# A change to a kernel

A Trainium2 kernel in raw Bass. Each change is traced through the code before it is run; then its result is given, and at the end why.

## The inputs

From the reference program:

~~~python
kernel_name = 'mk_flamingo_gated_d1_seqx_r2_0bf9e9'
~~~

The reference program's inputs, by name, type and shape:

~~~text
x: float32 [16, 256, 1024]
ctx_512: float32 [16, 256, 256]
g_xattn: float32 [1]
g_ffn: float32 [1]
L0_ffn_w_cls: float32 [64, 1024]
L0_ffn_bias: float32 [64]
L0_ffn_w_gate_up: float32 [32, 1024, 1024]
L0_ffn_w_down: float32 [32, 512, 1024]
~~~

## The kernel

This version passes the check below. Parts that the changes do not touch are left out, as marked.

~~~python
from contextlib import ExitStack
import concourse.bass as bass
from concourse import mybir
F32 = mybir.dt.float32
F16 = mybir.dt.float16
I32 = mybir.dt.int32
U32 = mybir.dt.uint32
ALU = mybir.AluOpType
ACT = mybir.ActivationFunctionType
AXX = mybir.AxisListType.X
P = 128
D = 32
G = 4
KV = 8
NH = G * KV
S = 256
T2 = S // P
H = NH * D
KB = H // P
NROUTED = 32
NALL = 64
TOPK = 8
CAP = 512
CT = CAP // P
UP_COLUMNS = {1: P, 2: 7 * P // 4, 3: 3 * P, 4: CAP}
# ... lines 26 to 30 left out
XS_SCALE = 64.0
C_SCALE = 16.0
W_SCALE = 256.0
A_SCALE = 32.0
# ... lines 35 to 40 stand in the diff
HALF = 1024
BLOCK_ORDER = (1, 2, 3, 0)
Y_BANK = (4, 0, 2, 4)
FREE = 2
Y_FREE = 8
LATE_BATCHES = 4
class Tally:
    def __init__(self, engine, sem, base=0):
        self.engine, self.sem, self.base, self.n = engine, sem, base, 0
    def add(self, instruction):
        instruction.then_inc(self.sem, 1)
        self.n += 1
        return self.base + self.n
    def wait(self, value=None):
        self.engine.wait_ge(self.sem, self.base + self.n if value is None else value)
    def close(self, steps):
        assert self.n == steps, (self.n, steps)
def gated_block_kernel(nc, x, ctx_512, g_xattn, g_ffn, w_cls, bias, w_gate_up, w_down, out, nb=16, ne=NROUTED):
    ntok = nb * S
    nq = ne + 1
    cut = nb - LATE_BATCHES
    x_v = x.rearrange("b (t p) h -> b p t h", p=P)
    c_v = ctx_512.rearrange("b (t p) h -> b p t h", p=P)
    o_v = out.rearrange("b (t p) h -> b p t h", p=P)
# ... lines 65 to 73 stand in the diff
        stack = [whole]
        def sb(name, shape, dt=F32):
            return stack[-1].enter_context(nc.sbuf_tensor(name, shape, dt))
        def sem(name):
            return whole.enter_context(nc.semaphore(name))
        psum = whole.enter_context(nc.psum_tensor("psum", [P, 8, 512], F32))
        ident = sb("ident", [P, P], F16)
        spare = sb("spare", [P, 5])
        filled = sb("filled", [1, NROUTED + 1], I32)
# ... lines 83 to 88 stand in the diff
        stack.append(first)
        x1 = sb("x1", [P, T2, H])
        xq = sb("xq", [P, T2, H])
        qf = sb("qf", [P, 2, 2, S])
        qh = sb("qh", [P, 2, 4, S], F16)
# ... lines 94 to 105 left out
        xs = sb("xs", [P, T2, 2, H], F16)
# ... lines 107 to 122 left out
        tg_ff = sb("tg_ff", [P, 1])
        bias_b = sb("bias_b", [P, NALL])
# ... lines 125 to 133 stand in the diff
        lexp = sb("lexp", [P, T2, NALL])
        lsum = sb("lsum", [P, T2])
        lrec = sb("lrec", [P, T2])
# ... lines 137 to 144 stand in the diff
        wsum = sb("wsum", [P, T2, 1])
        wzero = sb("wzero", [P, T2, 1])
        wrec = sb("wrec", [P, T2, 1])
        wfac = sb("wfac", [P, T2, 1])
        wtree = sb("wtree", [P, 2 * T2, NROUTED // 2])
        wpair = sb("wpair", [P, T2, 2])
        wroot = sb("wroot", [P, T2, 1])
        coef = sb("coef", [P, T2, NROUTED])
# ... lines 153 to 161 stand in the diff
        dest0 = sb("dest0", [P, 2, T2], I32)
        entry0 = sb("entry0", [P, 2, T2, 2], I32)
        wcraw = at[0:NALL, 0].rearrange("p h d -> p (h d)")
        wcpair = prob[0:NALL, 0, :].bitcast(F16).rearrange("p (u h) -> p u h", u=2)
# ... lines 166 to 181 stand in the diff
        ps_o = psum[:, 6, :].rearrange("p (t g d) -> p t g d", t=T2, g=G)
        X_BANK = (5, 7)
        ps_x = [psum[:, k, :] for k in X_BANK]
        ps_w16 = psum[:, 4, :].bitcast(F16)
        ps_x16 = [psum[:, k, :].bitcast(F16) for k in X_BANK]
        ps_gu = psum[:, 0:4, :].rearrange("p (r h) n -> p r h n", r=2)
        ps_g16 = [psum[:, 6, :].bitcast(F16), psum[:, 7, :].bitcast(F16)]
        ps_early16 = [psum[:, 0, :].bitcast(F16), psum[:, 1, :].bitcast(F16)]
# ... lines 190 to 195 left out
        x2_out, pairs_out = sem("x2_out"), sem("pairs_out")
        lists_set = sem("lists_set")
        lists_out = [sem("lists_out0"), sem("lists_out1")]
# ... lines 199 to 201 left out
        gathered = sem("gathered")
        first_in = [sem(f"first_in{c}") for c in range(CT)]
# ... lines 204 to 209 stand in the diff
        pool_order = sem("pool_order")
# ... lines 211 to 218 left out
        qlo_ready = sem("qlo_ready")
        khi_ready = sem("khi_ready")
        kd_ready = sem("kd_ready")
        x_full = sem("x_full")
# ... lines 223 to 233 left out
        mask_ready = sem("mask_ready")
        entry_ready = sem("entry_ready")
        list_ready = sem("list_ready")
# ... lines 237 to 244 left out
        y_full, y_free = sem("y_full"), sem("y_free")
        def on(b, lag):
            return not isinstance(b, int) or 0 <= b + lag < nb
        def at_step(b, n):
            return isinstance(b, int) and b == n
# ... lines 250 to 292 left out
        def early(b):
            return isinstance(b, int) and b >= nb
        def on_pool(b):
            return not (isinstance(b, int) and b >= nb - 3)
        def apart(b):
            return isinstance(b, int) and b >= nb - 2
        def is_first(b):
            return isinstance(b, int) and b == 0
# ... lines 301 to 309 left out
        def weights_of(e):
            return 0 if is_first(e) else e - 1
        def first_wait(eng):
            for c in range(CT):
                eng.wait_ge(first_in[c], 16)
        block = whole.enter_context(nc.Block())
        @block.sync
        def _(sp):
# ... lines 318 to 355 left out
            def maxima_rows(b, par, hf):
# ... lines 357 to 359 left out
                for part in range(2):
                    sp.dma_start(qs[96 + part:97 + part, par, hs:hs + NH // 2, :],
                                 mrow[16 * part:16 * part + 16, hf, :]).then_inc(mrow_in[hf], 16)
# ... lines 363 to 366 left out
            def store_x2(b):
                sp.wait_ge(x2_ready, b + 1)
# ... lines 369 to 375 stand in the diff
                    sp.wait_ge(x_full, of_r(b - 1, "L"))
                sp.dma_start_transpose(xt[:, t].rearrange("p a k s -> p (a k) s"),
                                       xs[:, t].rearrange("p a h -> p (a h)")).then_inc(xt_in[t], 16)
# ... lines 379 to 385 left out
            def step(b, par):
                if at_step(b, nb - 1):
                    for half_out in lists_out:
                        sp.wait_ge(half_out, 8 * T2 * TOPK * cut)
                    get_gslots(0, 0)
                    sp.dma_start(slots[:, 0], lists_v[0]).then_inc(slots_in[0], 16)
# ... lines 392 to 409 left out
                if on(b, 0):
# ... lines 411 to 416 stand in the diff
                    load_r(b)
# ... lines 418 to 442 left out
            def weights(e, i):
# ... lines 444 to 448 left out
                if i < FB:
                    for h in range(2):
                        sp.dma_start(wraw[:, i, h * HALF:(h + 1) * HALF].rearrange("p (k f) -> p k f", k=KB),
                                     gu_v[weights_of(e)][:, :, h, i * P:(i + 1) * P]).then_inc(w_in[i], 16)
                else:
                    for h in range(2):
                        sp.dma_start(wraw[:, i, h * 1024:(h + 1) * 1024].rearrange("p (k f) -> p k f", k=FB // 2),
                                     dn_v[weights_of(e)][:, 2 * h:2 * h + 2, (i - FB) * 512:(i - FB + 1) * 512]).then_inc(w_in[i], 16)
            def get_gslots(e, par):
                if isinstance(e, int) and e == 2:
                    first_wait(sp)
                elif not (isinstance(e, int) and e < 2):
                    sp.wait_ge(gathered, 16 * CT * (e - 2))
# ... lines 462 to 465 left out
            def step2(e, par, last):
# ... lines 467 to 472 stand in the diff
                    get_gslots(1, 1)
                    sp.dma_start(slots[:, 1], lists_v[1]).then_inc(slots_in[1], 16)
                    for half_out in lists_out:
                        sp.wait_ge(half_out, 8 * T2 * TOPK * nb)
# ... lines 477 to 487 left out
            sp.wait_ge(added, 16 * CT * nq)
        @block.gpsimd
        def _(pool):
            def const(ins):
                ins.then_inc(pool_order, 1)
                pool_n[0] += 1
                pool.wait_ge(pool_order, pool_n[0])
            pool_n = [0]
            const(pool.iota(empty[:], pattern=[[0, (NROUTED + 1) * CT], [0, 2]], base=int(NO_SLOT), channel_multiplier=0))
            pool.memset(ident[:], 0.0).then_inc(consts, 1)
            pool.wait_ge(consts, 1)
            const(pool.affine_select(out=ident[:], in_=ident[:], compare_op=ALU.not_equal, fill=1.0, base=0,
                                     pattern=[[-1, P]], channel_multiplier=1))
            const(pool.memset(ones[:], 1.0))
            const(pool.memset(identf[:], 0.0))
            const(pool.affine_select(out=identf[:], in_=identf[:], compare_op=ALU.not_equal, fill=1.0, base=0,
                                     pattern=[[-1, P]], channel_multiplier=1))
# ... lines 505 to 517 stand in the diff
            const(pool.memset(kd[:, :, :, 96:], 0.0))
            const(pool.memset(kd[:, :, :, 96:98], M_SCALE))
            pool.memset(half[:], -0.5).then_inc(consts, 1)
            pool.wait_ge(consts, 2)
            chain = const
# ... lines 523 to 529 left out
            def low_q(b, k):
                taken, n = q_taken(b, f"Q{k}")
                pool.wait_ge(taken, n)
                pool.tensor_tensor(ql[:, k // 2, 2 * (k % 2):2 * (k % 2) + 2], qf[:, k % 2],
                                   qh[:, k // 2, 2 * (k % 2):2 * (k % 2) + 2], ALU.subtract).then_inc(qlo_ready, 1)
            def max_pairs(b, hf):
# ... lines 536 to 538 left out
                chain(pool.tensor_scalar(mneg[:], mx[:, :, hf * 16:hf * 16 + 16], -1.0 / M_SCALE, None, ALU.mult))
                chain(pool.tensor_copy(mpair[:, hf, :, 0, :], mneg[:]))
                pool.tensor_tensor(mpair[:, hf, :, 1, :], mneg[:], mpair[:, hf, :, 0, :], ALU.subtract).then_inc(mpair_ready, 1)
            def factors(b):
# ... lines 543 to 548 stand in the diff
                for half_e in (8, 4, 2):
                    chain(pool.tensor_tensor(wtree[:, :, 0:half_e], wtree[:, :, 0:half_e], wtree[:, :, half_e:2 * half_e], ALU.add))
                chain(pool.tensor_tensor(wpair[:].rearrange("p t a -> p (t a)").unsqueeze(2), wtree[:, :, 0:1], wtree[:, :, 1:2], ALU.add))
                chain(pool.tensor_tensor(wsum[:], wpair[:, :, 0:1], wpair[:, :, 1:2], ALU.add))
                chain(pool.tensor_scalar(wsum[:], wsum[:], ROUTE_EPS, None, ALU.add))
                chain(pool.tensor_tensor(wroot[:, :, 0], wsum[:, :, 0], half[:], ALU.pow))
                chain(pool.tensor_tensor(wrec[:], wroot[:], wroot[:], ALU.mult))
                chain(pool.tensor_tensor(wzero[:], wpair[:, :, 1:2], wrec[:], ALU.mult))
# ... lines 557 to 583 stand in the diff
                pool.wait_ge(entry_ready, b + 1)
                if after is not None:
                    pool.wait_ge(v_full, after)
                for n in range(first, last):
                    pool.indirect_dma_start(
                        out=lists, out_offset=bass.IndirectOffsetOnAxis(ap=dest[:, par, n:n + 1].bitcast(U32), axis=0),
                        in_=entry[:, par, n, :], in_offset=None, bounds_check=(NROUTED + 1) * CAP - 1,
                        oob_is_err=False).then_inc(lists_out[par], 16)
            def scatter_first(b):
                pool.wait_ge(first_ready, b - nb + 3)
                for t in range(T2):
                    pool.indirect_dma_start(
                        out=lists, out_offset=bass.IndirectOffsetOnAxis(ap=dest0[:, b % 2, t:t + 1].bitcast(U32), axis=0),
                        in_=entry0[:, b % 2, t, :], in_offset=None, bounds_check=(NROUTED + 1) * CAP - 1,
                        oob_is_err=False).then_inc(first_out, 16)
# ... lines 599 to 604 stand in the diff
            def gather_rows(e, par):
# ... lines 606 to 631 stand in the diff
                    if kv == 5 and on(b, 1):
                        max_pairs(b + 1, 0)
                    if kv in Q_SLOT and on(b, 2):
                        low_q(b + 2, Q_SLOT[kv])
# ... lines 636 to 650 stand in the diff
                        scatter(b - 3, 1 - par, first, first + share[kv], 8 * b + kv - 2)
# ... lines 652 to 655 left out
            n0 = pool_n[0]
            def carry_wait(n):
# ... lines 658 to 671 stand in the diff
            def add(e, par, last):
                pool.wait_ge(slots_in[par], 8 * e + 16 if par == 0 else 8 * (e + 1))
                if not is_first(e):
                    pool.wait_ge(added, 16 * CT * e)
                for i, c in enumerate(BLOCK_ORDER):
                    pool.wait_ge(y_free, 8 * e + 2 * (i + 1) + Y_FREE)
                    carry_wait((CT + 1) * e + i + 2 - (max(0, e + 3 - nq) if isinstance(e, int) else 0))
                    pool.indirect_dma_start(
                        out=o_rows, out_offset=bass.IndirectOffsetOnAxis(ap=slots[:, par, c, 0:1].bitcast(U32), axis=0),
                        in_=ys[:, par, c, :], in_offset=None, bounds_check=ntok - 1, oob_is_err=False,
                        compute_op=ALU.add).then_inc(added, 16)
# ... lines 683 to 696 left out
        def _(act):
# ... lines 698 to 731 left out
            def q_stack(b, k):
# ... lines 733 to 738 left out
                rows = ps_x[x].rearrange("p (k s) -> p k s", k=2)
# ... lines 740 to 747 left out
            def router_exp(b):
                act.wait_ge(lneg_ready, b + 1)
                for t in range(T2):
                    act.activation(lexp[:, t], lg[:, t], ACT.Exp, bias=lneg[:, t:t + 1],
                                   scale=1.0 / (XS_SCALE * W_SCALE)).then_inc(lexp_ready, 1)
            def exps(b, kv, tt):
# ... lines 754 to 756 left out
                for pr in range(2):
                    act.wait_ge(t_full, 32 * b + 4 * kv + 2 * tt + pr + 1)
                    act.activation(prob[:, u, 512 * pr:512 * pr + 512], ps_t[:, pr], ACT.Exp,
                                   scale=1.0 / (XS_SCALE * C_SCALE * float(D) ** 0.5)).then_inc(t_free, 1)
# ... lines 761 to 766 left out
            def gu_hi(e, j, h):
# ... lines 768 to 771 left out
                act.activation(wgu[:, j, h, 0], wraw[:, j, h * HALF:(h + 1) * HALF], ACT.Copy,
                               scale=W_SCALE).then_inc(wgu_hi, 1)
            def dn_hi(e, n2):
# ... lines 775 to 777 left out
                act.activation(wdn[:, n2, 0], wraw[:, FB + n2], ACT.Copy, scale=W_SCALE).then_inc(wdn_hi, 1)
            def silu(e, j):
# ... lines 780 to 782 left out
                act.activation(sg[:, j % 2], ps_gu[:, j % 2, 0], ACT.Silu, scale=1.0 / (XS_SCALE * W_SCALE)).then_inc(sg_ready, 1)
# ... lines 784 to 789 left out
            def y_out(e, par, i, n2):
                c = BLOCK_ORDER[i]
# ... lines 792 to 799 stand in the diff
                        exps(b, kv, 0)
# ... lines 801 to 856 left out
            def take_second(u):
                c, part = u // 2, u % 2
# ... lines 859 to 906 left out
        def _(dve):
            setup = Tally(dve, dve_order)
            def link(ins, tally):
                tally.add(ins)
                tally.wait()
# ... lines 912 to 925 left out
            def carry_wait(tally):
                tally.add(dve.memset(spare[:, 0:1], 0.0))
# ... lines 928 to 930 left out
            def norm_var(which, tally):
# ... lines 932 to 936 left out
                scale = XS_SCALE ** -2
# ... lines 938 to 965 left out
            def residual(b, tally):
# ... lines 967 to 971 left out
                dve.scalar_tensor_tensor(out=x2[:].rearrange("p t h -> p (t h)"), in0=at[:].rearrange("p t h d -> p (t h d)"),
                                         scalar=tg_at[:], in1=xr[:].rearrange("p t h -> p (t h)"),
                                         op0=ALU.mult, op1=ALU.add).then_inc(x2_ready, 1)
# ... lines 975 to 977 left out
            def low_x(b, t):
                dve.wait_ge(xhi_ready, 4 * b + 2 * t + 2)
                dve.tensor_tensor(xs[:, t, 1], xn[:, t], xs[:, t, 0], ALU.subtract).then_inc(xs_ready, 1)
            def bc(ap, shape):
                return ap.to_broadcast(shape)
            def router_a(b, tally):
                x = x_bank("L", step_r(b, "L"))
                dve.wait_ge(x_full, of_r(b, "L"))
                dve.tensor_reduce(lg[:], ps_x[x][:, 0:2 * T2 * NALL].rearrange("p (t a e) -> p t e a", t=T2, a=2),
                                  AXX, ALU.add).then_inc(x_free[x], 1)
                dve.wait_ge(x_free[x], before("L", step_r(b, "L")) + 1)
                link(dve.tensor_reduce(lmax[:], lg[:], AXX, ALU.max), tally)
# ... lines 990 to 997 stand in the diff
                link(dve.tensor_tensor(biased[:], score[:], bc(bias_b[:].unsqueeze(1), [P, T2, NALL]), ALU.add), tally)
                carry_wait(tally)
                for t in range(T2):
# ... lines 1001 to 1018 stand in the diff
                tally.add(dve.tensor_reduce(wzero[:, :, 0], wsel[:, :, NROUTED:], AXX, ALU.add))
                tally.wait()
                link(dve.tensor_scalar(wsum[:], wsum[:], ROUTE_EPS, None, ALU.add), tally)
                link(dve.reciprocal(wrec[:], wsum[:]), tally)
                link(dve.tensor_tensor(wzero[:], wzero[:], wrec[:], ALU.mult), tally)
# ... lines 1024 to 1030 stand in the diff
                px = ps_x[x][:, 0:3 * NROUTED].rearrange("p (t e) -> p t e", t=3)
                link(dve.tensor_tensor(pos[:], px[:, 0:2], bc(carry[:].unsqueeze(1), [P, T2, NROUTED]), ALU.add), tally)
                dve.tensor_tensor(carry[:], px[:, 2], carry[:], ALU.add).then_inc(x_free[x], 1)
                tally.wait()
# ... lines 1035 to 1082 stand in the diff
                return orders(3) + own(3) * (b - 3)
            def gu_lo(e, j, h):
                dve.wait_ge(wgu_hi, 2 * FB * e + 2 * j + h + 1)
                dve.scalar_tensor_tensor(out=wgu[:, j, h, 1], in0=wraw[:, j, h * HALF:(h + 1) * HALF], scalar=W_SCALE,
                                         in1=wgu[:, j, h, 0], op0=ALU.mult, op1=ALU.subtract).then_inc(wgu_lo, 1)
            def dn_lo(e, n2):
                dve.wait_ge(wdn_hi, 2 * e + n2 + 1)
                dve.scalar_tensor_tensor(out=wdn[:, n2, 1], in0=wraw[:, FB + n2], scalar=W_SCALE, in1=wdn[:, n2, 0],
                                         op0=ALU.mult, op1=ALU.subtract).then_inc(wdn_lo, 1)
            def take_t(e, u):
                c, part = u // 2, u % 2
                dve.wait_ge(gt_full, 8 * e + u + 1)
                dve.tensor_copy(xgt[:, part, :, c * P:(c + 1) * P],
                                (ps_early16 if is_first(e) else ps_g16)[u % 2].rearrange("p (k t) -> p k t", k=KB)).then_inc(gt_free, 1)
            def gate_up(e, j):
# ... lines 1098 to 1102 left out
                dve.scalar_tensor_tensor(out=a32[:, j % 2], in0=ps_gu[:, j % 2, 1],
                                         scalar=A_SCALE / (XS_SCALE * W_SCALE), in1=sg[:, j % 2],
                                         op0=ALU.mult, op1=ALU.mult).then_inc(a32_ready, 1)
# ... lines 1106 to 1109 left out
            def step(b, par):
                tally = Tally(dve, dve_order, orders(b))
                def scored(kv, t):
                    if kv == 0 and on(b, 0):
                        maxima(b, KV - 1, t)
                    if kv > 0 and on(b, 1):
# ... lines 1116 to 1124 stand in the diff
                        stats_x(b - 1, 0, tally)
                    if kv == 4 and on(b, 2):
# ... lines 1127 to 1143 left out
                        gate_up(0, 2)
                    if kv == 7 and on(b, -2):
# ... lines 1146 to 1151 stand in the diff
                    if kv < 3 and on(b, -1):
                        heads_out(b - 1, kv + KV - 3, tally)
# ... lines 1154 to 1157 left out
                        norm_var(0, tally)
                    if kv == 1 and on(b, 2):
# ... lines 1160 to 1165 stand in the diff
                        router_rows()
                    if kv == 1 and at_step(b, nb):
# ... lines 1168 to 1236 left out
        def _(pe):
            pe.wait_ge(consts, 2)
            def router_rows():
                pe.wait_ge(setup_act, 2)
                pe.wait_ge(setup_dve, 3)
                for u in range(2):
                    if u:
                        pe.wait_ge(setup_dve, 4)
                    for k in range(KB):
                        mm = pe.transpose(ps_w16[:, k * NALL:(k + 1) * NALL], wcpair[:, u, k * P:(k + 1) * P], ident[0:NALL, 0:NALL])
# ... lines 1247 to 1262 left out
            def m_transpose(b, hf):
                pe.wait_ge(mpair_ready, 2 * b + hf + 1)
                px = take_bank(f"M{hf}", step_p(b, f"M{hf}"))
                for t in range(T2):
                    mm = pe.transpose(px[0:32, t * P:(t + 1) * P], mpair[:, hf, t].rearrange("p a h -> p (a h)"), ident[:])
                mm.then_inc(x_full, 1)
            def scores(b, par, kv, t):
# ... lines 1270 to 1273 left out
                for pr in range(2):
# ... lines 1275 to 1277 left out
                    for i in range(2):
                        h = head(kv, 2 * pr + i)
                        mm = pe.matmul(ps_s[:, pr, i * S:(i + 1) * S], qs[0:96, par, h, t * P:(t + 1) * P],
# ... lines 1281 to 1292 left out
            def values(b, par, kv, u):
# ... lines 1294 to 1300 left out
                for tt in range(2):
                    for i in range(2):
                        g = 2 * u + i
                        mm = pe.matmul(ps_v[VW * i:VW * (i + 1), u, :], vf[:, par, tt, kv, :],
# ... lines 1305 to 1307 left out
            def o_transpose(b, kv):
# ... lines 1309 to 1312 left out
                for t in range(T2):
                    for u in range(G // 2):
                        mm = pe.transpose(ps_o[:, t, 2 * u:2 * u + 2, :].rearrange("p g d -> p (g d)"),
                                          ot[:, kv % 2, u, t * P:(t + 1) * P], identf[:])
                mm.then_inc(o_full, 1)
            def logits(b):
                take_bank("L", b + 2)
                px = ps_x[x_bank("L", b + 2)]
                for t in range(T2):
                    pe.wait_ge(xt_in[t], 16 * (b + 1))
                    for part in range(2):
                        for k in range(KB):
                            mm = pe.matmul(px[:, t * 2 * NALL:(t + 1) * 2 * NALL], xt[:, t, part, k, :],
# ... lines 1326 to 1339 left out
            def t_rows(e, u, skipped=0):
                c, part = u // 2, u % 2
# ... lines 1342 to 1345 left out
                elif u == 0:
# ... lines 1347 to 1353 stand in the diff
                    if kv == 0 and on(b, 0):
# ... lines 1355 to 1397 left out
            def up_half(n, s, w, nt, h):
                pe.wait_ge(wgu_lo, 2 * n + h + 1)
                for k in range(KB):
                    for a, c in TERMS:
                        mm = pe.matmul(ps_gu[:, s, h, 0:UP_COLUMNS[nt]], w[:, a, k, :], xgt[:, c, k, 0:UP_COLUMNS[nt]],
# ... lines 1403 to 1421 left out
            def down_part(c, n2, k):
                i = BLOCK_ORDER.index(c)
                w = wdn[:, n2].rearrange("p a (k h) -> p a k h", k=FB)
                for a, o in ((0, 0), (1, 0), (0, 1)):
                    mm = pe.matmul(psum[:, Y_BANK[i] + n2, :], apair[:, o, k, c * P:(c + 1) * P], w[:, a, k, :],
# ... lines 1427 to 1524 left out
~~~

## The check

Each version is built for the chip and then run in the instruction-level simulator with its race detector on. The run must end, and the outputs must be finite and agree with the reference within bounds. A version can fail by a data race, a semaphore race, a deadlock, NaN or inf, wrong values, a read of memory that it has not written, or a refusal by the build. The simulator fills memory that was never written with NaN and refuses most reads of bytes that still belong to an earlier tile.

## Change 1, to the kernel above

~~~diff
--- before.py
+++ after.py
@@ -35,6 +35,7 @@
 M_SCALE = 32768.0
 VW = 2 * D
 NO_SLOT = float(1 << 20)
+XW = 2 * H + 2 * NROUTED
 FILLS = ["M1", "Q0", "L", "Q1", "M0", "Q2", "C", "Q3"]
 Q_SLOT = {3: 0, 4: 1, 6: 2}
 CHUNKS = FB + 2
@@ -65,9 +66,10 @@
     o_rows = out.rearrange("b s h -> (b s) h")
     gu_v = w_gate_up.rearrange("e (k p) (h f) -> e p k h f", p=P, h=2)
     dn_v = w_down.rearrange("e (k p) h -> e p k h", p=P)
-    pairs = nc.dram_tensor("pairs", [ntok, 2 * H], F16).ap()
+    pairs = nc.dram_tensor("pairs", [ntok, XW // 2], I32).ap()
     lists = nc.dram_tensor("lists", [(NROUTED + 1) * CAP, 2], I32).ap()
-    pairs_v = pairs.rearrange("(b t p) h -> b p t h", p=P, t=T2)
+    pairs_v = pairs[:, 0:H].rearrange("(b t p) h -> b p t h", p=P, t=T2)
+    coefs_v = pairs[:, H:XW // 2].rearrange("(b t p) h -> b p t h", p=P, t=T2)
     lists_v = lists.rearrange("(e c p) w -> e p c w", p=P, c=CT)
     lists_all = lists.rearrange("(p a) w -> p (a w)", p=P)
     with ExitStack() as whole:
@@ -83,6 +85,7 @@
         before_cut = sb("before_cut", [1, 1])
         nothing = sb("nothing", [P, 1])
         xgt = sb("xgt", [P, 2, KB, CAP], F16)
+        cexp = sb("cexp", [P, 2, CT, 1])
         gslots = sb("gslots", [P, 2, CT, 2], I32)
         slots = sb("slots", [P, 2, CT, 2], I32)
         first = ExitStack()
@@ -125,9 +128,7 @@
         identf = sb("identf", [P, P])
         tri = sb("tri", [P, P], F16)
         ones = sb("ones", [P, P], F16)
-        iota_e = sb("iota_e", [P, NROUTED])
         slot0 = sb("slot0", [P, NROUTED])
-        token = sb("token", [P, T2, TOPK])
         lg = sb("lg", [P, T2, NALL])
         lmax = sb("lmax", [P, T2])
         lneg = sb("lneg", [P, T2])
@@ -137,8 +138,6 @@
         score = sb("score", [P, T2, NALL])
         biased = sb("biased", [P, T2, NALL])
         top = sb("top", [P, T2, TOPK])
-        topi = sb("topi", [P, T2, TOPK], U32)
-        topf = sb("topf", [P, T2, TOPK])
         left = sb("left", [P, T2, NALL])
         mask = sb("mask", [P, T2, NALL], F16)
         wsel = sb("wsel", [P, T2, NALL])
@@ -153,9 +152,8 @@
         pos = sb("pos", [P, T2, NROUTED])
         place = sb("place", [P, T2, NROUTED])
         carry = sb("carry", [P, NROUTED])
-        hot = sb("hot", [P, T2, TOPK, NROUTED])
-        pick = sb("pick", [P, 2, T2, TOPK, NROUTED])
-        picked = sb("picked", [P, 2, T2 * TOPK])
+        key = sb("key", [P, T2, NROUTED])
+        keyed = sb("keyed", [P, 2, T2, TOPK])
         dest = sb("dest", [P, 2, T2 * TOPK], I32)
         entry = sb("entry", [P, 2, T2 * TOPK, 2], I32)
         spot0 = sb("spot0", [P, 2, T2])
@@ -166,16 +164,17 @@
         empty = sb("empty", [P, (NROUTED + 1) * CT, 2], I32)
         stack.pop()
         first.close()
-        xg = sb("xg", [P, CT, 2, H], F16)
+        xg = sb("xg", [P, CT, XW], F16)
         wraw = sb("wraw", [P, CHUNKS, 2048])
         wgu = sb("wgu", [P, FB, 2, 2, HALF], F16)
         sg = sb("sg", [P, 2, CAP])
         a32 = sb("a32", [P, 2, CAP])
-        sb("gap_a", [P, 512])
+        sb("gap_a", [P, 384])
         apair = sb("apair", [P, 2, FB, CAP], F16)
         sb("gap_b", [P, 1024])
         wdn = sb("wdn", [P, 2, 2, 2048], F16)
         ys = sb("ys", [P, 2, CT, H])
+        xgc = xg[:, :, 2 * H:XW].bitcast(F32)
         ps_s = psum[:, 0:2, :]
         ps_t = psum[:, 2:4, :]
         ps_v = psum[:, 4, :].rearrange("p (u s) -> p u s", u=G // 2)
@@ -204,6 +203,7 @@
         filled_set = sem("filled_set")
         xg_clear = sem("xg_clear")
         none_set = sem("none_set")
+        coef_ready, coefs_out, coef_set = sem("coef_ready"), sem("coefs_out"), sem("coef_set")
         added = sem("added")
         consts = sem("consts")
         dve_order = sem("dve_order")
@@ -369,7 +369,10 @@
                 sp.dma_start(o_v[b], x2[:]).then_inc(x2_out, 16)
             def store_pairs(b):
                 sp.wait_ge(xs_ready, 2 * b + 2)
-                sp.dma_start(pairs_v[b], xs[:].rearrange("p t a h -> p t (a h)")).then_inc(pairs_out, 16)
+                sp.dma_start(pairs_v[b], xs[:].rearrange("p t a h -> p t (a h)").bitcast(I32)).then_inc(pairs_out, 16)
+            def store_coefs(b):
+                sp.wait_ge(coef_ready, b + 1)
+                sp.dma_start(coefs_v[b], coef[:].bitcast(I32)).then_inc(coefs_out, 16)
             def turn_x(b, t):
                 sp.wait_ge(xs_ready, 2 * b + t + 1)
                 if b > 0 and t == 0:
@@ -411,6 +414,8 @@
                     maxima_rows(b, par, 1)
                 if on(b, -1):
                     store_x2(b - 1)
+                if on(b, -3) and b <= nb:
+                    store_coefs(b - 3)
                 if on(b, 1) and not at_step(b, -1):
                     load_v(b + 1, 1 - par)
                 if on(b, 0):
@@ -467,6 +472,8 @@
                 if is_first(e):
                     for i in range(CHUNKS):
                         weights(1, i)
+                        if i in (1, 2):
+                            store_coefs(nb - 3 + i)
                     for half_out in lists_out:
                         sp.wait_ge(half_out, 8 * T2 * TOPK * (nb - 2))
                     sp.wait_ge(first_out, 2 * 16 * T2)
@@ -505,13 +512,12 @@
             const(pool.memset(vf[:, :, :, :, D:], 1.0))
             const(pool.affine_select(out=tri[:], in_=ones[:], compare_op=ALU.is_gt, fill=0.0, base=0,
                                      pattern=[[1, P]], channel_multiplier=-1))
-            const(pool.iota(iota_e[:], pattern=[[1, NROUTED]], base=0, channel_multiplier=0,
-                            allow_small_or_imprecise_dtypes=True))
+            const(pool.memset(entry[:], 0))
+            const(pool.memset(entry0[:], 0))
+            const(pool.iota(entry0[:, :, :, 0], pattern=[[S, 2], [P, T2]], base=(nb - 2) * S, channel_multiplier=1))
             const(pool.iota(slot0[:], pattern=[[CAP, NROUTED]], base=CAP - int(NO_SLOT), channel_multiplier=0,
                             allow_small_or_imprecise_dtypes=True))
             const(pool.memset(slot0[:, 0:1], -NO_SLOT))
-            const(pool.iota(token[:], pattern=[[P, T2], [0, TOPK]], base=0, channel_multiplier=1,
-                            allow_small_or_imprecise_dtypes=True))
             const(pool.memset(half[:], -0.5))
             const(pool.memset(spare[:, 3:4], 0.0))
             const(pool.memset(carry[:], 0.0))
@@ -543,6 +549,8 @@
                 pool.wait_ge(mask_ready, b + 1)
                 if b == 0:
                     pool.wait_ge(setup_dve, 2)
+                else:
+                    pool.wait_ge(coefs_out, 16 * b)
                 chain(pool.tensor_tensor(wsel[:], score[:], mask[:], ALU.mult))
                 parts = wsel[:].rearrange("p t (a e) -> p (t a) e", a=2)
                 chain(pool.tensor_tensor(wtree[:], parts[:, :, 0:16], parts[:, :, 16:32], ALU.add))
@@ -557,27 +565,14 @@
                 chain(pool.tensor_scalar(wzero[:], wzero[:], ROUTE_SCALE, 1.0, ALU.mult, ALU.add))
                 chain(pool.tensor_tensor(wfac[:], wzero[:], wrec[:], ALU.mult))
                 chain(pool.tensor_tensor(wfac[:, :, 0], wfac[:, :, 0], tg_ff[:].to_broadcast([P, T2]), ALU.mult))
-                chain(pool.tensor_tensor(coef[:], wsel[:, :, 0:NROUTED], wfac[:].to_broadcast([P, T2, NROUTED]), ALU.mult))
-            def picks(b, part):
-                sums = pick[:].rearrange("p w t k e -> p (w t k) e")
-                picked_t = picked[:].rearrange("p w n -> p (w n)").unsqueeze(2)
-                if part == 0:
-                    pool.wait_ge(list_ready, b + 1)
-                    for w, src in ((0, place), (1, coef)):
-                        chain(pool.tensor_tensor(pick[:, w], hot[:], src[:].unsqueeze(2).to_broadcast([P, T2, TOPK, NROUTED]),
-                                                 ALU.mult))
-                    return
-                for half_e in (16, 8, 4, 2):
-                    chain(pool.tensor_tensor(sums[:, :, 0:half_e], sums[:, :, 0:half_e], sums[:, :, half_e:2 * half_e], ALU.add))
-                chain(pool.tensor_tensor(picked_t, sums[:, :, 0:1], sums[:, :, 1:2], ALU.add))
+                pool.tensor_tensor(coef[:], wsel[:, :, 0:NROUTED], wfac[:].to_broadcast([P, T2, NROUTED]), ALU.mult).then_inc(coef_ready, 1)
+                pool.wait_ge(coef_ready, b + 1)
             def entries(b, par):
+                pool.wait_ge(list_ready, T2 * (b + 1))
                 if b > 1:
                     pool.wait_ge(lists_out[par], 8 * T2 * TOPK * (b - par))
-                pool.tensor_scalar(dest[:, par], picked[:, 0], NO_SLOT, None, ALU.add).then_inc(pool_order, 1)
-                pool.tensor_copy(entry[:, par, :, 1].bitcast(F32), picked[:, 1]).then_inc(pool_order, 1)
-                pool_n[0] += 2
-                chain(pool.tensor_copy(entry[:, par, :, 0], token[:].rearrange("p t k -> p (t k)")))
-                pool.tensor_scalar(token[:], token[:], float(S), None, ALU.add).then_inc(entry_ready, 1)
+                chain(pool.tensor_scalar(dest[:, par], keyed[:, par].rearrange("p t k -> p (t k)"), -1.0, NO_SLOT, ALU.mult, ALU.add))
+                pool.iota(entry[:, par, :, 0], pattern=[[P, T2], [0, TOPK]], base=b * S, channel_multiplier=1).then_inc(entry_ready, 1)
             def scatter(b, par, first, last, after=None):
                 if b == 0 and first == 0:
                     pool.wait_ge(lists_set, 16)
@@ -599,6 +594,7 @@
             def gather_first():
                 pool.wait_ge(gslots_in[0], 16)
                 pool.wait_ge(pairs_out, 16 * cut)
+                pool.wait_ge(coefs_out, 16 * cut)
                 pool.wait_ge(xg_clear, 1)
                 chain(pool.tensor_tensor(spare[:, 2:3], spare[:, 3:4], spare[:, 3:4], ALU.mult))
                 gather_rows(0, 0)
@@ -606,26 +602,30 @@
                 rows = cut * S if is_first(e) else ntok
                 for c in range(CT):
                     pool.indirect_dma_start(
-                        out=xg[:, c].rearrange("p a h -> p (a h)"), out_offset=None, in_=pairs[0:rows],
+                        out=xg[:, c].bitcast(I32), out_offset=None, in_=pairs[0:rows],
                         in_offset=bass.IndirectOffsetOnAxis(ap=gslots[:, par, c, 0:1].bitcast(U32), axis=0),
                         bounds_check=rows - 1, oob_is_err=False).then_inc(first_in[c] if is_first(e) else gathered, 16)
+            def keep(e, par):
+                if is_first(e):
+                    first_wait(pool)
+                else:
+                    pool.wait_ge(gathered, 16 * CT * e)
+                if not (isinstance(e, int) and e < 2):
+                    pool.wait_ge(y_free, 8 * (e - 1) + Y_FREE)
+                pool.tensor_copy(cexp[:, par], xgc[:, :, bass.ds(weights_of(e), 1)]).then_inc(coef_set, 1)
             SHARE = (0, 0, 3, 3, 2, 3, 1, 2)
             LATE = (0, 0, 3, 3, 3, 3, 4, 0)
             def step(b, par):
                 for kv in range(KV):
-                    if kv == 0 and on(b, -3) and not early(b):
-                        picks(b - 3, 0)
                     if kv == 0 and on(b, 2):
                         norm1(b + 2)
                     if kv == 0 and on(b, 0):
                         max_pairs(b, 1)
-                    if kv == 0 and on(b, -3) and not early(b):
-                        picks(b - 3, 1)
                     if kv == 1 and at_step(b, nb - 1):
                         gather_first()
                     elif kv == 1 and on(b, -4) and not early(b):
                         scatter(b - 4, par, 14, 16, 8 * b + kv - 2)
-                    if kv == 1 and on(b, -3) and not early(b):
+                    if kv == 1 and on(b, -3) and (not early(b) or at_step(b, nb)):
                         entries(b - 3, 1 - par)
                     if kv == (3 if early(b) or at_step(b, nb - 1) else 4) and on(b, -1):
                         norm2(b - 1)
@@ -636,15 +636,19 @@
                     if kv == 6 and on(b, -2) and on_pool(b - 2):
                         factors(b - 2)
                     if at_step(b, nb):
+                        if kv == 2:
+                            keep(0, 0)
                         if kv in (2, 3):
                             scatter(b - 3, 1 - par, 9 * (kv - 2), 9 if kv == 2 else T2 * TOPK)
                     elif at_step(b, nb + 1):
                         if kv == 3:
                             scatter_first(b - 3)
+                            entries(b - 3, 1 - par)
                             scatter(b - 3, 1 - par, 0, 12)
                     elif early(b):
                         if kv == 3:
                             scatter_first(b - 3)
+                            entries(b - 3, 1 - par)
                     elif kv >= 2 and on(b, -3):
                         share = LATE if at_step(b, nb - 1) or at_step(b, nb - 2) else SHARE
                         first = sum(share[:kv])
@@ -658,14 +662,20 @@
                 pool.wait_ge(pool_order, n0 + n)
                 pool.tensor_tensor(spare[:, 2:3], spare[:, 3:4], spare[:, 3:4], ALU.mult).then_inc(pool_order, 1)
             pool.wait_ge(pairs_out, 16 * nb)
+            pool.wait_ge(coefs_out, 16 * nb)
             pool.wait_ge(x2_out, 16 * nb)
             def gather(e, par):
                 pool.wait_ge(gslots_in[par], 8 * e + 16 if par == 0 else 8 * (e + 1))
                 pool.wait_ge(gt_full, 8 * e)
+                if not (isinstance(e, int) and e == 1):
+                    keep(e - 1, 1 - par)
+                pool.wait_ge(coef_set, e)
                 carry_wait(0 if isinstance(e, int) and e == 1 else (CT + 1) * (e - 2) + 1)
                 gather_rows(e, par)
             def gather_none():
                 pool.wait_ge(gt_full, 8 * nq)
+                keep(nq - 1, (nq - 1) % 2)
+                pool.wait_ge(coef_set, nq)
                 pool.iota(gslots[:, nq % 2], pattern=[[0, CT], [0, 2]], base=int(NO_SLOT), channel_multiplier=0).then_inc(none_set, 1)
                 pool.wait_ge(none_set, 1)
                 gather_rows(nq, nq % 2)
@@ -792,8 +802,10 @@
                 act.wait_ge(y_full, 8 * e + 2 * i + n2 + 1)
                 if not (isinstance(e, int) and e < 2) and i == 0 and n2 == 0:
                     act.wait_ge(added, 16 * CT * (e - 1))
+                if i == 0 and n2 == 0:
+                    act.wait_ge(coef_set, e + 1)
                 act.activation(ys[:, par, c, n2 * 512:(n2 + 1) * 512], psum[:, Y_BANK[i] + n2, :], ACT.Copy,
-                               scale=slots[:, par, c, 1:2].bitcast(F32)).then_inc(y_free, 1)
+                               scale=cexp[:, par, c]).then_inc(y_free, 1)
             def step(b, par):
                 for kv in range(KV):
                     if on(b, 0):
@@ -990,8 +1002,8 @@
                 dve.tensor_scalar(lneg[:], lmax[:], -1.0 / (XS_SCALE * W_SCALE), None, ALU.mult).then_inc(lneg_ready, 1)
             def router_b(b, tally):
                 dve.wait_ge(lexp_ready, 2 * b + 2)
-                if not is_first(b):
-                    dve.wait_ge(entry_ready, b)
+                if not is_first(b) and on_pool(b - 1):
+                    dve.wait_ge(coef_ready, b)
                 link(dve.tensor_reduce(lsum[:], lexp[:], AXX, ALU.add), tally)
                 link(dve.reciprocal(lrec[:], lsum[:]), tally)
                 link(dve.tensor_tensor(score[:], lexp[:], bc(lrec[:].unsqueeze(2), [P, T2, NALL]), ALU.mult), tally)
@@ -1001,18 +1013,17 @@
                     tally.add(dve.max(top[:, t], biased[:, t]))
                 tally.wait()
             def router_i(b, tally):
-                if not is_first(b):
-                    dve.wait_ge(entry_ready, b)
+                if not is_first(b) and on_pool(b - 1):
+                    dve.wait_ge(coef_ready, b)
                 tally.wait()
                 carry_wait(tally)
                 for t in range(T2):
-                    tally.add(dve.max_index(topi[:, t], top[:, t], biased[:, t]))
                     tally.add(dve.match_replace(left[:, t], top[:, t], biased[:, t], -1e30))
                 tally.wait()
                 dve.tensor_tensor(mask[:], left[:], biased[:], ALU.not_equal).then_inc(mask_ready, 1)
-                tally.add(dve.tensor_copy(topf[:], topi[:]))
             def router_w(b, tally):
                 dve.wait_ge(mask_ready, b + 1)
+                dve.wait_ge(coefs_out, 16 * b)
                 tally.wait()
                 link(dve.tensor_tensor(wsel[:], score[:], mask[:], ALU.mult), tally)
                 tally.add(dve.tensor_reduce(wsum[:, :, 0], wsel[:], AXX, ALU.add))
@@ -1024,7 +1035,8 @@
                 link(dve.tensor_scalar(wzero[:], wzero[:], ROUTE_SCALE, 1.0, ALU.mult, ALU.add), tally)
                 link(dve.scalar_tensor_tensor(out=wfac[:, :, 0], in0=wzero[:, :, 0], scalar=tg_ff[:], in1=wrec[:, :, 0],
                                               op0=ALU.mult, op1=ALU.mult), tally)
-                link(dve.tensor_tensor(coef[:], wsel[:, :, 0:NROUTED], bc(wfac[:], [P, T2, NROUTED]), ALU.mult), tally)
+                dve.tensor_tensor(coef[:], wsel[:, :, 0:NROUTED], bc(wfac[:], [P, T2, NROUTED]), ALU.mult).then_inc(coef_ready, 1)
+                dve.wait_ge(coef_ready, b + 1)
             def positions(b, tally):
                 x = x_bank("C", step_r(b, "C"))
                 dve.wait_ge(x_full, of_r(b, "C"))
@@ -1035,48 +1047,33 @@
                 link(dve.tensor_tensor(place[:], pos[:], bc(slot0[:].unsqueeze(1), [P, T2, NROUTED]), ALU.add), tally)
                 link(dve.scalar_tensor_tensor(out=place[:], in0=pos[:], scalar=float(CAP), in1=place[:],
                                               op0=ALU.is_lt, op1=ALU.mult), tally)
-                dve.tensor_tensor(hot[:].rearrange("p t k e -> p (t k) e"),
-                                  bc(iota_e[:].unsqueeze(1), [P, T2 * TOPK, NROUTED]),
-                                  bc(topf[:].rearrange("p t k -> p (t k)").unsqueeze(2), [P, T2 * TOPK, NROUTED]),
-                                  ALU.is_equal).then_inc(list_ready, 1)
                 if isinstance(b, int) and b == cut - 1:
                     dve.wait_ge(x_free[x], before("C", step_r(b, "C")) + 1)
                     tally.add(dve.tensor_scalar(slot0[:, 0:1], carry[:, 0:1], -1.0, float(CAP) - NO_SLOT, ALU.mult, ALU.add))
                     link(dve.tensor_scalar(before_cut[:], carry[0:1, 0:1], float(CAP), None, ALU.min), tally)
             def first_entries(b, tally):
-                dve.wait_ge(list_ready, b + 1)
-                tally.wait()
+                dve.wait_ge(mask_ready, b + 1)
                 link(dve.tensor_tensor(spot0[:, b % 2], place[:, :, 0], mask[:, :, 0], ALU.mult), tally)
-                tally.add(dve.tensor_scalar(dest0[:, b % 2], spot0[:, b % 2], NO_SLOT, None, ALU.add))
-                tally.add(dve.tensor_copy(entry0[:, b % 2, :, 1].bitcast(F32), coef[:, :, 0]))
-                link(dve.tensor_copy(entry0[:, b % 2, :, 0], token[:, :, 0]), tally)
+                link(dve.tensor_scalar(dest0[:, b % 2], spot0[:, b % 2], NO_SLOT, None, ALU.add), tally)
                 dve.memset(place[:, :, 0:1], 0.0).then_inc(first_ready, 1)
-            def entries_a(b, tally):
-                dve.wait_ge(list_ready, b + 1)
+            def keys(b, par, tally):
+                dve.wait_ge(mask_ready, b + 1)
                 if apart(b):
                     dve.wait_ge(first_ready, b - nb + 3)
-                if not on_pool(b - 1):
-                    tally.wait()
-                else:
-                    dve.wait_ge(entry_ready, b)
-                for w, src in ((0, place), (1, coef)):
-                    for t in range(T2):
-                        tally.add(dve.tensor_tensor(pick[:, w, t], hot[:, t], bc(src[:, t].unsqueeze(1), [P, TOPK, NROUTED]), ALU.mult))
-            def entries_b(b, par, tally):
-                tally.wait()
-                link(dve.tensor_reduce(picked[:], pick[:].rearrange("p w t k e -> p w (t k) e"), AXX, ALU.add), tally)
+                if not is_first(b):
+                    dve.wait_ge(list_ready, T2 * b)
                 if not (isinstance(b, int) and b < 2):
-                    dve.wait_ge(lists_out[par], 8 * T2 * TOPK * (b - par))
-                tally.add(dve.tensor_scalar(dest[:, par], picked[:, 0], NO_SLOT, None, ALU.add))
-                tally.add(dve.tensor_copy(entry[:, par, :, 1].bitcast(F32), picked[:, 1]))
-                link(dve.tensor_copy(entry[:, par, :, 0], token[:].rearrange("p t k -> p (t k)")), tally)
-                dve.tensor_scalar(token[:], token[:], float(S), None, ALU.add).then_inc(entry_ready, 1)
-                dve.wait_ge(entry_ready, b + 1)
-            N_A, N_OUT, N_R1, N_R2, N_W, N_R3 = 7, 1, 7, 26, 9, 8
+                    dve.wait_ge(entry_ready, b - 1)
+                link(dve.scalar_tensor_tensor(out=key[:], in0=place[:], scalar=-1.0, in1=mask[:, :, 0:NROUTED],
+                                              op0=ALU.mult, op1=ALU.mult), tally)
+                carry_wait(tally)
+                for t in range(T2):
+                    dve.max(keyed[:, par, t], key[:, t]).then_inc(list_ready, 1)
+            N_A, N_OUT, N_R1, N_R2, N_W = 7, 1, 7, 24, 8
             def own(b):
                 return (N_A * on(b, 2) + N_OUT * (3 * on(b, -1) + 5 * on(b, 0))
-                        + N_R1 * on(b, -1) + (N_R2 - N_W * on_pool(b - 2)) * on(b, -2) + N_R3 * (on(b, -3) and early(b))
-                        + 4 * (on(b, -2) and apart(b - 2)) + 2 * at_step(b, cut + 1))
+                        + N_R1 * on(b, -1) + (N_R2 - N_W * on_pool(b - 2)) * on(b, -2)
+                        + 2 * (on(b, -2) and apart(b - 2)) + 2 * at_step(b, cut + 1))
             def orders(b):
                 if isinstance(b, int):
                     return sum(own(i) for i in range(-2, b))
@@ -1116,9 +1113,6 @@
                         maxima(b + 1, kv - 1, t)
                 for kv in range(KV):
                     scored(kv, 0)
-                    if kv == 0 and early(b) and on(b, -3):
-                        entries_a(b - 3, tally)
-                        entries_b(b - 3, 1 - par, tally)
                     if kv == 0 and on(b, 2):
                         stats_q(b + 2, 0, tally)
                     if kv == 3 and on(b, -1):
@@ -1146,6 +1140,7 @@
                         positions(b - 2, tally)
                         if apart(b - 2):
                             first_entries(b - 2, tally)
+                        keys(b - 2, par, tally)
                     if kv == 7 and at_step(b, nb + 1):
                         act_lo(0, 2)
                     scored(kv, 1)
@@ -1160,6 +1155,7 @@
                         norm_shift(0, nth_norm1(b + 2))
                     if kv == 1 and at_step(b, nb - 2):
                         dve.wait_ge(x_full, of_q(nb - 1, "Q3"))
+                        dve.wait_ge(qlo_ready, 4 * nb)
                         dve.memset(xg[:], 0.0).then_inc(xg_clear, 1)
                     if kv == 5 and at_step(b, -2):
                         constants()
@@ -1347,7 +1343,7 @@
                     pe.wait_ge(gathered, 16 * CT * e)
                 pe.wait_ge(gt_free, 8 * e + u - 1 + FREE)
                 for k in range(KB):
-                    mm = pe.transpose((ps_early16 if is_first(e) else ps_g16)[u % 2][:, k * P:(k + 1) * P], xg[:, c, part, k * P:(k + 1) * P], ident[:])
+                    mm = pe.transpose((ps_early16 if is_first(e) else ps_g16)[u % 2][:, k * P:(k + 1) * P], xg[:, c, part * H + k * P:part * H + (k + 1) * P], ident[:])
                 mm.then_inc(gt_full, 1 + 2 * skipped)
             def step(b, par):
                 def scored(kv, t):
~~~

### Trace

1. Hunks in order.
- `XW` = 2*1024+64 = 2112 F16. `pairs` becomes I32 rows of 1056 words, split into `pairs_v` (0:1024) and `coefs_v` (1024:1056).
- `cexp` is added, 32 B. `iota_e`, `token`, `topi`, `topf`, `hot`, `pick`, `picked` go; `key`, `keyed` come.
- `xg` grows to 4*2112*2 = 16896 B; `gap_a` shrinks by 512 B; `xgc` views the coefficient columns.
- Semaphores `coef_ready`, `coefs_out`, `coef_set` are added.
- Sync: `store_coefs`. Pool: constants, `factors`, `entries`, `keep`, gathers. ACT: scale from `cexp`.
- DVE: `router_b`, `router_i`, `router_w`, `positions`, `first_entries`, `keys`, the counts, the `xg` clear. PE: flat `xg` index.

2. Shapes of the new rows. `xs` is 2*1024 F16 per token, so 1024 I32, matching `pairs[:, 0:H]`. `coef` is `[P, T2, 32]` F32, matching 32 I32 words. A gather fills `xg[:, c].bitcast(I32)`, 1056 words, equal to a `pairs` row. PE reads `part * H + k * P`, the old `(a h)` order. `xgc` starts at F16 index 2048, is F32 aligned and gives 32 columns. The shapes agree.

3. Does the key recover destinations? `slot0` for class e is (e+1)*512 − 2^20, so `place` is destination − NO_SLOT, or zero past capacity. `key` = −place*mask is positive for a selected in-capacity class and zero otherwise. `dve.max` returns eight values from 32, and at most eight are selected. `dest` = −key + 2^20 is the slot, or NO_SLOT, which `bounds_check` drops. All integers lie below 2^24, so fp32 is exact. Token order among the eight does not matter, because `entry` word 0 is the token for all eight. `entry0` gets (nb−2)*256 + 256*i + 128*t + p; block nb−2 has index 0 for an even `nb`. Words 1 are zeroed by the memsets and no longer feed anything. This closes.

4. DVE order counts. Step sums per block: `router_a` 1 (`lmax`), `router_b` 4 links + 1 carry + 2 max = 7, `router_i` 1 carry + 2 = 3, `router_w` 8, `positions` 3, `keys` 1 link + 1 carry = 2. Total 24 = `N_R2`; the pool case subtracts `N_W` = 8. The old count 1+7+6+9+3 = 26 matches the old constant, so `carry_wait` counts one. `first_entries` has two links, matching `2 * (on(b, -2) and apart(b - 2))`. The old early `N_R3` calls are gone together with their term.

5. Reuse of `coef`. `factors(b)` waits `coefs_out` 16b, and `store_coefs(b-1)` runs at sync step b+2, the step in which pool does `factors(b)`. For b=1 that is sync step 3, `store_coefs(0)`, whose `coef_ready` 1 came at pool step 2. Blocks 13 to 15 are written by DVE (with `nb=16`): `router_w(13)` at step 15 waits 208, reached when block 12 is stored at sync step 15. `router_w(14)` at step 16 waits 224, supplied at sync step 16 (`b <= nb`). `router_w(15)` waits 240, which needs `store_coefs(14)` after `weights(1, 1)`. Could that cycle? `weights(1, 0..1)` must wait for consumers of `wraw` chunks 0 and 1; those waits and the exact DVE placement (lines 444–448, 1127–1143) are left out. The visible `gate_up(0, 2)` stands before `kv == 7`, showing expert 0's first chunks are consumed around these steps. No cycle is visible. Each store needs a coefficient produced after the previous store landed, so increments of `coefs_out` cannot mix; the Trainium skill's DMA page says only the full 16 means landed, and that is what is waited for.

6. Reuse of `score`, `mask`, `biased`, `place`. `router_b(b)` and `router_i(b)` wait `coef_ready` b where pool read the previous block; `coef` is the last op of a chained sequence, so the earlier reads are over. For a block treated on DVE, the same tally orders it. `keys(b)` reads `mask` after `mask_ready` b+1, `place` after linked writes, and after `first_ready` where column 0 is cleared. `key` is rewritten only after `list_ready` T2*b, `keyed[par]` only after `entry_ready` b−1, which the iota of `entries(b-2)` posts after the chained `dest` read. At b=2 that is 1; at b=15 it is 14, from `entries(13)` at pool step 16. No gap.

7. `entries` and scatter. `dest[par]` and `entry[par]` wait 128*(b−par) on `lists_out[par]`: for b=2 that is 256 = 16 scatters*16. `entries(13)` runs at step 16 kv 1, `entries(14)` at 17, `entries(15)` at 18, each before its visible scatter.

8. `keep` counts. `keep(0, 0)` at step 16 waits `first_in`; `gather(e)` for e≥2 calls `keep(e-1)`; `gather_none` calls `keep(nq-1)`. That is nq increments, and `coef_set` e is waited before `gather_rows(e)` overwrites `xg`. `keep(e-1)` waits `gathered` 64*(e−1), exactly gathers 1..e−1. `cexp[par]` overwrite waits `y_free` 8*(e−1)+8, meaning expert e−2's eight reads ended given the base of `Y_FREE`. Does the pool block itself? `carry_wait((CT + 1) * (e - 2) + 1)` shows adds 0..e−3 precede `gather(e)`, while `keep(e-1)` needs only expert e−3's outputs. ACT waits `coef_set` e+1 before its first use, and its scale `cexp[:, par, c]` is a legal `[P,1]` F32. Column `weights_of(e)` matches the weights used.

9. Unwritten rows. `dve.memset(xg[:], 0.0)` covers all 2112 columns before `gather_first`. Dropped slots hold zeros or older finite rows, and `o_rows` adds for them are out of bounds. `gather_first` waits `coefs_out` 16*12 for `pairs[0:3072]`; later gathers wait 16*nb. Every row column read has been written.

10. Aliasing. `x1` and `xq` take 16384 B; `xg` now enters `qf` by 512 B, in `qf[:, 0]`. The added `dve.wait_ge(qlo_ready, 4 * nb)` follows `low_q` reads, and the Q3 fill is already awaited, so `qf` is finished. Could the wait hang? The Q0..Q2 slots of block nb−1 run at pool step nb−3; where Q3's increment comes is left out, but it depends on `x_full` already waited for. `wraw` through `a32` move up 512 B, ending at 107008; `gap_a` of 1536 B returns `apair` to 108544. `wraw` chunk 0 reaches 25088 B, 512 B past `qh`, into a tensor on a left-out line, and tensors behind `picked` move down about 6 KiB. The waits covering those are not printed, so this residual risk stays without a demonstrated fault.

11. Weighing. No certain fault appears. The riskiest new access is the clear of `xg` over `qf`, closed by `dve.wait_ge(qlo_ready, 4 * nb)`; the main doubt is the shifted overlay. The forecast is a pass, with a race over the moved overlay as the likeliest alternative.

Verdict before the run: it passes the check (chance of passing: 63 in 100).

### Result

The version passed the check.

## Why change 1 passed

A near version failed with a data race:

~~~text
RaceCondition: Single-core race (core 0)
WRITE(xg) without proper synchronization with prior op READ(qf) which is Pool instruction #561, but this WRITE is only synchronized with Pool instructions through #557.
Prior Instruction I-2808 :  PL TensorTensor wait:S[x_free1]>=58 out=[dt.float16@ql_set+1024:[[2048, 128], [1, 512]]] in=[dt.float32@qf_set:[[1024, 128], [1, 512]], dt.float16@qh_set+1024:[[2048, 128], [1, 512]]] op=AluOpType.subtract  update:S[qlo_ready]++1
Current Instruction I-7228 : DVE Memset wait:S[x_full]>=117 out=[dt.uint32@xg_set:[[4224, 128], [1, 4224]]] mode=Const constant=0  update:S[xg_clear]++1
~~~

From that version to this one:

~~~diff
--- before.py
+++ after.py
@@ -1156,4 +1156,5 @@
                     if kv == 1 and at_step(b, nb - 2):
                         dve.wait_ge(x_full, of_q(nb - 1, "Q3"))
+                        dve.wait_ge(qlo_ready, 4 * nb)
                         dve.memset(xg[:], 0.0).then_inc(xg_clear, 1)
                     if kv == 5 and at_step(b, -2):
~~~

The riskiest access is `dve.memset(xg[:], 0.0)`. `xg` grew from 4\*2048\*2 = 16384 B to 4\*2112\*2 = 16896 B per partition. The overlaid `x1` and `xq` take 16384 B together, so the old `xg` stopped where `qf` begins. The new one covers the first 512 B of `qf[:, 0]`.

The near version kept only `dve.wait_ge(x_full, of_q(nb - 1, "Q3"))`, printed as `x_full` >= 117. That covers Pool only through #557. The message names I-7228, the memset, against I-2808, Pool #561, a read of `qf`. Its `ql_set+1024` output and `qf_set` offset 0 are `low_q` with k = 2, which reads `qf[:, 0]`. A full x bank says nothing of that later subtract.

The two versions differ in one line, `dve.wait_ge(qlo_ready, 4 * nb)`. `low_q` posts `qlo_ready` on its subtract, so the full count (64 at `nb=16`) follows the read.

The deciding rule comes from the message and the code: between engines, a write to reused bytes needs a wait that orders it after their earlier readers, here on the semaphore that the subtract posts.

On a chip. No chip run of this version is shown, and a pass in the simulator leaves that open.

The trace in hindsight. Step 10 decided it, computing the 512 B overlap and naming the `qlo_ready` wait.

Step 3, "`slot0` for class e is (e+1)*512 − 2^20", is false for class 0: `pool.memset(slot0[:, 0:1], -NO_SLOT)` makes it −2^20, later changed at `cut - 1`. The key argument survives. Step 7, "each before its visible scatter", is false for block 15: the early branch prints `entries` but no block scatter after it.

The 24, 208, 224, 240 and 107008 recount. Step 5's missing cycle, step 10's Q3 increment and the tensors under the moved overlay rested on left-out lines. The pass settles, for the simulator, the store ordering and that overlay.

To carry over. When a buffer overlaid on freed tensors grows, add up the bytes to find which old tensor it newly enters, then check that the waits before its first write order it after that tensor's last reader, not only after an earlier producer.
